# A change to a kernel

A Trainium2 kernel in raw Bass. Each change is traced through the code before it is run; then its result is given, and at the end why.

## The inputs

From the reference program:

~~~python
kernel_name = 'mk_lm_tower_d2_tok_ids4096_r4_b8214f'
~~~

The reference program's inputs, by name, type and shape:

~~~text
x: int32 [2, 1024]
L0_tok_dim_embedding: float32 [50257, 8]
L0_tok_compatibility: float32 [8, 8]
L0_attn_Wq: float32 [1024, 1024]
L0_attn_Wk: float32 [1024, 256]
L0_attn_Wv: float32 [1024, 256]
L0_attn_Wo: float32 [1024, 1024]
L0_ffn_W_base: float32 [1024, 1024]
L0_ffn_b_base: float32 [1024]
L0_ffn_W_router: float32 [8, 1024]
L0_ffn_A: float32 [8, 16, 1024]
L0_ffn_B: float32 [8, 1024, 16]
L1_attn_Wq: float32 [1024, 1024]
L1_attn_Wk: float32 [256, 1024]
L1_attn_Wv: float32 [256, 1024]
L1_attn_Wo: float32 [1024, 1024]
L1_ffn_A: float32 [8, 16, 1024]
L1_ffn_B: float32 [8, 1024, 16]
L1_ffn_Wr: float32 [8, 1024]
L1_ffn_br: float32 [8]
~~~

## The kernel

This version passes the check below. Parts that the changes do not touch are left out, as marked.

~~~python
from contextlib import ExitStack
from itertools import count
import concourse.bass as bass
from concourse import mybir
ALU = mybir.AluOpType
ACT = mybir.ActivationFunctionType
AX_X = mybir.AxisListType.X
F32 = mybir.dt.float32
BF16 = mybir.dt.bfloat16
I32 = mybir.dt.int32
U32 = mybir.dt.uint32
ds = bass.ds
P = 128
B = 2
T = 1024
D = 1024
NT = B * T // P
TT = T // P
# ... lines 19 to 22 left out
DH = D // H
HALF = DH // 2
# ... lines 25 to 30 left out
BANK = 512
C = 8
NE = 8
# ... lines 34 to 38 left out
KEEP = 128
AIM = KEEP - 3.5
# ... lines 41 to 43 left out
NS = 2 * (TT - 1)
# ... lines 45 to 48 left out
WIDE = 2.0 ** 116
ALL_KEPT = -1e17
# ... lines 51 to 72 left out
def layer_norm(nc, dve, x, stats, mv, rstd, out, gather=True):
# ... lines 74 to 92 left out
def token_map(nc, ids, embedding, compat, const, h_dram, w, w_in, w_dram, same, next_h, next_h_in, next_hn, next_hn_ready):
    with ExitStack() as ctx:
        sb = lambda n, s, d=F32: ctx.enter_context(nc.sbuf_tensor(n, s, d))
        ps = lambda n, s: ctx.enter_context(nc.psum_tensor(n, s, F32))
        sem = lambda n: ctx.enter_context(nc.semaphore(n))
# ... lines 98 to 112 left out
        ids_in, const_in, rows_in = sem("t_ids_in"), sem("t_const_in"), sem("t_rows_in")
# ... lines 114 to 117 left out
        with nc.Block() as block:
# ... lines 119 to 128 left out
            def _(sp):
                same.load(sp, const)
                sp.wait_ge(cleared, 1)
                for r in range(GROUPS):
                    sp.dma_start(cmat[:, r * DH:r * DH + C], compat).then_inc(const_in, 16)
# ... lines 134 to 145 left out
            def _(dve):
# ... lines 147 to 151 left out
                nc.vector.tensor_tensor(prob[:, :, :], rows[:, :, :], top[:, :].unsqueeze(2).to_broadcast([P, NT, C]),
                                        ALU.subtract).then_inc(shifted, 1)
# ... lines 154 to 162 left out
                for q in range(4):
                    dve.wait_ge(pT_done, q + 1)
                    nc.vector.tensor_copy(pT[:, q * BANK:(q + 1) * BANK],
                                          ps_t[:, q * BANK:(q + 1) * BANK]).then_inc(pT_ready, 1)
                for q in range(4):
                    dve.wait_ge(pc_done, q + 1)
                    nc.vector.tensor_copy(pcT[:, q * BANK:(q + 1) * BANK],
                                          ps_t[:, q * BANK:(q + 1) * BANK]).then_inc(pc_ready, 1)
# ... lines 171 to 174 left out
            def _(pe):
                pe.wait_ge(same_in, same.LOADED)
                pe.wait_ge(const_in, 16 * GROUPS)
# ... lines 178 to 209 left out
def wait_alone(eng, sem, value, met, met_value):
    if isinstance(value, int):
        eng.wait_ge(sem, value)
        return
    with eng.register(f"target_{next(NUMBERS)}") as target:
        eng.reg_mov(target, value)
        eng.wait_ge(met, met_value)
        eng.wait_ge(sem, target)
def project(nc, tag, w_in, use, same, h_dram, qk_dram, v_dram, w, h, h_in, rot, hn, hn_ready, first_normed, ahead):
    with ExitStack() as ctx:
        sb = lambda n, s, d=F32: ctx.enter_context(nc.sbuf_tensor(tag + n, s, d))
        ps = lambda n, s: ctx.enter_context(nc.psum_tensor(tag + n, s, F32))
        sem = lambda n: ctx.enter_context(nc.semaphore(tag + n))
        ident, rope, const_in = same.ident, same.rope, same.arrived
# ... lines 224 to 241 left out
        with nc.Block() as block:
            @block.sync
            def _(sp):
                def load(j, par):
                    wait_alone(sp, hn_ready, j + 1, const_in, same.LOADED)
                    h_at = j * P + 2 * P
                    sp.dma_start(h[:, par, :], h_dram[ds(h_at, P), :]).then_inc(h_in[par], 16)
                def store_v(j, par):
                    wait_alone(sp, v_ready, j + 1, const_in, same.LOADED)
# ... lines 251 to 253 left out
                def store_qk(j, par):
                    wait_alone(sp, lo_ready, j * NQ + NQ, const_in, same.LOADED)
# ... lines 256 to 268 left out
                for x in (*qk_out, *v_out):
                    sp.wait_ge(x, 16 * (TT // 2))
# ... lines 271 to 278 left out
            def _(pe):
# ... lines 280 to 315 left out
                pe.wait_ge(const_in, same.LOADED)
# ... lines 317 to 355 left out
            def _(dve):
# ... lines 357 to 365 left out
                def rotate(j, par, n):
# ... lines 367 to 382 left out
                    nc.vector.tensor_tensor(rot[:, par, a:e], rot[:, par, a:e], half[:, n, 0:e - a],
                                            ALU.add).then_inc(rope_done, 1)
                def rests(j, par):
                    for t, (a, n) in enumerate(TURNS):
                        dve.wait_ge(hi_ready, j * NQ + (t + 1))
                        nc.vector.tensor_tensor(rest[:, a:a + n], ps_qk[:, t, 0:n], qkT[:, par, a:a + n],
                                                ALU.subtract).then_inc(rest_ready, 1)
                def lows(j, par):
                    dve.drain()
                    for t, (a, n) in enumerate(TURNS):
                        dve.wait_ge(mid_ready, j * NQ + (t + 1))
                        nc.vector.tensor_tensor(qkT[:, par, 2 * QK + a:2 * QK + a + n], rest[:, a:a + n],
                                                qkT[:, par, QK + a:QK + a + n], ALU.subtract).then_inc(lo_ready, 1)
# ... lines 396 to 409 left out
                dve.wait_ge(const_in, same.LOADED)
# ... lines 411 to 422 left out
def load_queries_keys(sp, gi, q, k, qk_dram, arrived, wait=None):
# ... lines 424 to 433 left out
def load_values(sp, gi, v, v_dram, arrived, wait=None):
# ... lines 435 to 438 left out
    sp.dma_start(v, v_dram[:, ds(v_at, TT * DH)].rearrange("p (t d) -> p t d", d=DH)).then_inc(arrived, 16)
# ... lines 440 to 455 left out
        at, there = rows[f * H:(f + 1) * H, :], dram[:, b * T + f * w:b * T + (f + 1) * w]
# ... lines 457 to 462 left out
def wait_met(eng, sem, value):
    if not (isinstance(value, int) and value <= 0):
        eng.wait_ge(sem, value)
def attention(nc, same, q, k, v, group_in, qk_dram, v_dram, o_dram, ahead, behind):
# ... lines 467 to 473 left out
    WIDE = TT + 1
# ... lines 475 to 488 left out
    with ExitStack() as ctx:
        sb = lambda n, s, d=F32: ctx.enter_context(nc.sbuf_tensor("a0_" + n, s, d))
        ps = lambda n, s: ctx.enter_context(nc.psum_tensor("a0_" + n, s, F32))
        sem = lambda n: ctx.enter_context(nc.semaphore("a0_" + n))
        ident, bias_f, const_in = same.ident, same.bias, same.arrived
        ident_b, bias_b = sb("ident_b", [P, P], BF16), sb("bias_b", [P, P], BF16)
# ... lines 495 to 502 left out
        ps_s, ps_t, ps_o = ps("ps_s", [P, 2, 2 * BANK]), ps("ps_t", [P, 2, BANK]), ps("ps_o", [P, 2, BANK])
# ... lines 504 to 516 left out
        with nc.Block() as block:
            @block.sync
            def _(sp):
                ahead(sp)
                def store(gi, x, it):
                    store_turned(sp, gi, o[:, x, :], o_dram, o_out[x],
                                 lambda: wait_alone(sp, o_ready, it * UNITS + (x + 1) * UPG, const_in, same.LOADED))
                with sp.Fori(0, LOOPS - 1) as it:
                    for x in range(2):
                        store(it * 2 + x, x, it)
                        load_queries_keys(sp, it * 2 + (2 + x), q[:, x, :, :, :], k[:, x, :, :], qk_dram, group_in[x],
                                          lambda: wait_alone(sp, o_out[x], it * 16 + 16, const_in, same.LOADED))
# ... lines 529 to 535 left out
            def _(pe):
                pe.wait_ge(const_ready, 1)
                def body(at, first, last):
                    def scores(s):
                        u, i, m, mine = PLAN[s % STEPS]
                        x = u // UPG
                        if s % (STEPS // 2) == 0:
                            pe.wait_ge(group_in[x], at(LOADED, (s // STEPS + 1) * LOADED))
                        wait_met(pe, shift_ready, at(STEPS, s - 1))
                        for a, w in chunks((i + 1) * P):
                            for y in range(2):
                                nc.tensor.matmul(ps_s[:, s % 2, a:a + w], q[:, x, y, m, i * P:(i + 1) * P],
                                                 k[:, x, y, a:a + w], start=(y == 0), stop=False,
                                                 skip_group_check=True)
                        nc.tensor.matmul(ps_s[:, s % 2, i * P:(i + 1) * P], ident_b[:, :], bias_b[:, :], start=False,
                                         stop=True, skip_group_check=True).then_inc(s_done, 1)
# ... lines 552 to 598 left out
            def _(pool):
                def body(at, first, last):
                    for u in range(UNITS):
                        wait_alone(pool, inv_ready, at(UNITS, u + 1), const_in, same.LOADED)
                        nc.gpsimd.tensor_copy(inv_wide[:, u % 2, :].rearrange("p (s c) -> p s c", c=DH),
                                              inv[:, u % 2, :].unsqueeze(2).to_broadcast([P, SPU, DH])).then_inc(wide_ready, 1)
                over_pairs(pool, body)
            @block.scalar
            def _(act):
                def body(at, first, last):
                    def exps(s):
# ... lines 610 to 613 left out
                        elif not first:
# ... lines 615 to 644 left out
            def _(dve):
                dve.wait_ge(const_in, same.LOADED)
                nc.vector.tensor_copy(ident_b[:, :], ident[:, :])
                nc.vector.tensor_copy(bias_b[:, :], bias_f[:, :]).then_inc(const_ready, 1)
                def body(at, first, last):
                    def fetch(s):
                        u, i, m, mine = PLAN[s % STEPS]
                        dve.wait_ge(s_done, at(STEPS, s + 1))
                        wait_met(dve, exp_done, at(STEPS, s - 3))
                        c, w = s % 4, (i + 1) * P
                        nc.vector.tensor_scalar(x_neg[:, c, 0:w], ps_s[:, s % 2, 0:w], -1.0, None, ALU.mult, ALU.min,
                                                accum_out=shift[:, c:c + 1]).then_inc(shift_ready, 1)
# ... lines 657 to 676 left out
                    if first:
                        fetch(0)
                        fetch(1)
                    for s in range(STEPS):
                        if s + 2 < STEPS or not last:
                            fetch(s + 2)
# ... lines 683 to 691 left out
def kept_attention(nc, same, tables, const_in, q, k, v, qk_in, v_in, arena, qk_dram, v_dram, o_dram, total_dram, inv_dram,
                   first_o, first_in, first_scaled, inverted, meanwhile):
    PAIRS = B * H // 2
    PPG = G // 2
    TILES = [(m, i) for m in range(2) for i in range(TT)]
    RANKED = [(m, i) for m, i in TILES if i]
    RISING = [(m, i) for i in range(TT) for m in range(2)]
    CH = [(n, m, i, a, w) for n, (m, i, a, w) in enumerate(
        (m, i, a, w) for i in range(TT) for a, w in chunks((i + 1) * P) for m in range(2))]
# ... lines 701 to 706 stand in the diff
        sem = lambda n: ctx.enter_context(nc.semaphore("a1_" + n))
        ident, bias_f = same.ident, same.bias
        ident_b, bias_b = sb("ident_b", [P, P], BF16), sb("bias_b", [P, P], BF16)
        table, iota, bits = tables
        third = sb("third", [P, 2 * SEG])
        xs = (arena[:, 0:2 * SEG], arena[:, 2 * SEG:4 * SEG], third[:, :])
        mask = sb("mask", [P, 2 * SEG], BF16)
        probT = sb("probT", [P, 4, BANK])
# ... lines 715 to 717 left out
        top, rest = sb("top", [P, 2 * TT]), sb("rest", [P, 2 * TT])
        top_b = sb("top_b", [P, 2, 2 * TT], BF16)
        top_parts, topT = sb("top_parts", [P, 3, P]), sb("topT", [SPLITS * 2 * TT, P], BF16)
        row_of, rows = sb("row_of", [SPLITS * 2 * TT, 2 * TT, P], BF16), sb("rows", [SPLITS * 2 * TT, 2 * TT])
        stats, two = sb("stats", [P, NS, 6]), sb("two", [P, 1])
        var, var_h, tmp, rs, dev, mean2 = (sb(n, [P, NS]) for n in ("var", "var_h", "tmp", "rs", "dev", "mean2"))
        state = sb("state", [P, 2, 5, NS])
        bracket = sb("bracket", [P, 2, 2, 2, NS])
        side = sb("side", [P, 2, NS], I32)
        ends = sb("ends", [P, 2, NS])
        span, new, open_ = sb("span", [P, 2, NS]), sb("new", [P, NS]), sb("open", [P, NS], I32)
        over, equal, gap = sb("over", [P, NS]), sb("equal", [P, NS]), sb("gap", [P, NS])
        rank, nine = sb("rank", [P, NS]), sb("nine", [P, NS, 9])
        hot, pick = sb("hot", [P, NS, 8]), sb("pick", [P, 2, NS, 8])
        ties, kept_on, all_on = sb("ties", [P, NS]), sb("kept_on", [P, NS]), sb("all_on", [P, NS])
        neg = sb("neg", [P, 2 * TT])
        limit = sb("limit", [P, NS])
        fail, marked = sb("fail", [P, NS]), sb("marked", [P, 16])
        code, codeT = sb("code", [P, 32]), sb("codeT", [P, 32])
        codes, failing = sb("codes", [1, P], I32), sb("failing", [1, 1], I32)
        best, floor = sb("best", [P, 8]), sb("floor", [P, 1])
        ps_s, ps_t, ps_o = ps("ps_s", [P, 2, 2 * BANK]), ps("ps_t", [P, 2, BANK]), ps("ps_o", [P, 2 * BANK])
        const_ready, o_out = sem("const_ready"), sem("o_out")
# ... lines 741 to 751 stand in the diff
            return dict(score=s + 1 < PAIRS, search=0 <= s < PAIRS, keep=0 <= s - 1 < PAIRS, value=0 <= s - 2 < PAIRS)
        ALL = dict(score=True, search=True, keep=True, value=True)
        FIRST_LOOP, BODY = 4, 6
        LOOPS = (PAIRS - 2 - FIRST_LOOP) // BODY
        def over_slots(eng, slot):
            for s in range(-1, FIRST_LOOP):
# ... lines 758 to 763 left out
        def share(seq, part, parts):
            return seq[len(seq) * part // parts:len(seq) * (part + 1) // parts]
        with nc.Block() as block:
            @block.sync
            def _(sp):
                def load_next(g):
                    load_queries_keys(sp, g + 1, q[:, :, :, :], k[:, :, :], qk_dram, qk_in,
                                      lambda: wait_alone(sp, s_done, g * (4 * TT) + 4 * TT, const_in, 48))
                def group(g, ahead, more):
                    if ahead:
                        load_next(g + 1)
                    for y in range(PPG):
                        store_heads(sp, g, y, o, o_dram, total_dram, o_out,
                                     lambda: wait_alone(sp, o_ready, g * PPG + (y + 1), const_in, 48))
# ... lines 778 to 784 left out
                    wait_alone(sp, o_out, g * 128 + 128, const_in, 48)
# ... lines 786 to 792 left out
            @block.tensor
            def _(pe):
                pe.wait_ge(const_ready, 1)
                def slot(s, turn_of, st):
                    par, old = turn_of % 2, (turn_of - 2) % 3
                    def scores(n):
# ... lines 799 to 813 stand in the diff
                        pe.wait_ge(probT_ready, (s - 2) * TURNED + max(n, 1))
                        for c in range(0, w, P):
                            at = ps_seg(m, i) + a + c
                            nc.tensor.matmul(to[:, c:c + P], xs[old][:, at:at + P], ident[:, :], start=(c == 0), stop=False,
                                             is_transpose=True, skip_group_check=True)
                        mm = nc.tensor.matmul(to.rearrange("p (b c) -> p b c", c=P), row_of[:, m * TT + i, :],
                                              topT[:, :].unsqueeze(1).to_broadcast([SPLITS * 2 * TT, w // P, P]),
                                              start=False, stop=(i == 0), skip_group_check=True)
                        for c in range(0, w if i else 0, P):
                            at = ps_seg(m, i) + a + c
                            mm = nc.tensor.matmul(to[:, c:c + P], mask[:, at:at + P], ident_b[:, :], start=False,
                                                  stop=True, skip_group_check=True)
                        mm.then_inc(turn_done, 1)
                    def turn_top():
                        pe.wait_ge(top_ready, s)
                        if not (isinstance(s, int) and s == 1):
                            pe.wait_ge(probT_ready, (s - 1) * TURNED)
                        nc.tensor.transpose(ps_t[:, 0, 0:P], top_parts[:, (turn_of - 1) % 3, :],
                                            ident[:, :]).then_inc(turn_done, 1)
                    def values(n):
                        pe.wait_ge(probT_ready, (s - 2) * TURNED + (n + 3))
                        _, _, i, a, w = CH[n]
# ... lines 836 to 840 left out
                                                      stop=(at == i), tile_position=(0, half))
                        mm.then_inc(pv_done, 1)
                    if st["value"]:
                        if par == 0:
                            pe.wait_ge(v_in, (s - 2) * 8 + 16)
                        pe.wait_ge(mask_ready, (s - 2) * NS + NS)
# ... lines 847 to 855 stand in the diff
                                values(n - 2)
                        values(NC - 2)
# ... lines 858 to 864 stand in the diff
            def _(act):
                def slot(s, turn_of, st):
                    par, mine = turn_of % 2, turn_of % 3
                    def evac(n, m, i, a, w):
                        act.wait_ge(turn_done, (s - 2) * TURNED + (n + 2))
                        nc.scalar.activation(probT[:, n % 4, 0:w], ps_t[:, (n + 1) % 2, 0:w], ACT.Exp).then_inc(probT_ready, 1)
                    def top_evac():
                        act.wait_ge(turn_done, (s - 1) * TURNED + 1)
                        nc.scalar.copy(topT[:, :], ps_t[0:SPLITS * 2 * TT, 0, 0:P]).then_inc(probT_ready, 1)
                    EVAC_PASSES, LEFT = 3, 2
                    PER = NC // EVAC_PASSES
                    counted = [sum(2 + i for _, i in RANKED[:n] if i > 1) for n in range(NS + 1)]
                    spread = [next(n for n in range(NS) if counted[n + 1] * (PER - LEFT) >= (c + 1) * counted[NS])
                              for c in range(PER - LEFT)] + [NS - 1] * LEFT
                    after = [p * NS + n for p in range(EVAC_PASSES) for n in spread]
                    def evacs(step):
                        if st["value"]:
                            for k, c in enumerate(CH):
                                if after[k] == step:
                                    evac(*c)
                    def count(p):
                        wait_alone(act, t_ready, s * PASSES + (p + 1), const_in, 48)
                        for n, (m, i) in enumerate(RANKED):
                            at, w = ps_seg(m, i), (i + 1) * P
                            if n in SHORT:
                                if n:
                                    act.drain()
                                evacs(p * NS + n)
                                continue
                            to = last[:, at:at + w] if p == PASSES - 1 else sign[:, off(i) + P:off(i) + P + w]
                            ins = nc.scalar.activation(to, xs[mine][:, at:at + w], ACT.Sign, scale=-1.0, saturate=False,
                                                       bias=state[:, par, 0, n:n + 1], accum_out=state[:, par, 3, n:n + 1])
                            if n < NS - 1:
                                evacs(p * NS + n)
                        ins.then_inc(signs_done, 1)
                        evacs(p * NS + NS - 1)
                    for p in range(PASSES):
                        if st["search"]:
                            count(p)
                        else:
                            for n in range(NS):
                                evacs(p * NS + n)
                        if p == EVAC_PASSES and st["keep"]:
                            top_evac()
                over_slots(act, slot)
            @block.gpsimd
            def _(pool):
                pool.wait_ge(const_in, 48)
# ... lines 913 to 964 stand in the diff
                        nc.gpsimd.tensor_scalar(neg[:, :], top[:, :], -1.0, 0.0, ALU.mult, ALU.add)
                        pool.drain()
                        nc.gpsimd.tensor_copy(top_b[:, 0, :], neg[:, :])
                        pool.drain()
                        nc.gpsimd.tensor_copy(hi, top_b[:, 0, :])
                        nc.gpsimd.tensor_tensor(rest[:, :], neg[:, :], top_b[:, 0, :], ALU.subtract)
                        pool.drain()
                        nc.gpsimd.tensor_copy(top_b[:, 1, :], rest[:, :])
                        pool.drain()
# ... lines 974 to 980 stand in the diff
            @block.vector
            def _(dve):
                dve.wait_ge(same.arrived, same.LOADED)
                dve.wait_ge(const_in, 48)
                nc.vector.tensor_copy(ident_b[:, :], ident[:, :])
                nc.vector.tensor_copy(bias_b[:, :], bias_f[:, :]).then_inc(const_ready, 1)
                nc.vector.memset(code[:, :], 0.0)
                nc.vector.memset(floor[:, :], MASKED)
                nc.vector.memset(marked[:, :], 0.0)
# ... lines 990 to 992 left out
                of = [ident[0:SPLITS * 2 * TT, c * 2 * TT:(c + 1) * 2 * TT] for c in range(SPLITS)]
                nc.vector.tensor_tensor(rows[:, :], of[0], of[1], ALU.add)
                dve.drain()
                nc.vector.tensor_tensor(rows[:, :], rows[:, :], of[2], ALU.add)
                dve.drain()
                nc.vector.tensor_copy(row_of[:, :, :], rows[:, :].unsqueeze(2).to_broadcast([SPLITS * 2 * TT, 2 * TT, P]))
                quantile, per_sign, aim = (table[:, k_, :] for k_ in range(3))
# ... lines 1000 to 1002 left out
                for z in range(2):
                    for c in (2, 4):
                        nc.vector.tensor_copy(state[:, z, c, :], aim)
                def slot(s, turn_of, st):
                    par, y = turn_of % 2, 1 - turn_of % 2
                    new_x, now_x, old_x = xs[(turn_of + 1) % 3], xs[turn_of % 3], xs[(turn_of - 1) % 3]
                    t, miss = state[:, par, 0, :], state[:, par, 1, :]
                    def count_short(p):
                        dve.drain()
                        for n in SHORT:
                            m, i = RANKED[n]
                            at = ps_seg(m, i)
                            short, tn = now_x[:, at:at + SHORT_W], state[:, par, 0, n:n + 1]
                            if p < PASSES - 1:
                                nc.vector.scalar_tensor_tensor(out=sign[:, m * SHORT_W:(m + 1) * SHORT_W], in0=short, scalar=tn,
                                                               in1=two[:, :].to_broadcast([P, SHORT_W]), op0=ALU.is_lt,
                                                               op1=ALU.mult, saturate=False,
                                                               accum_out=state[:, par, 3, n:n + 1])
                            else:
                                nc.vector.tensor_scalar(last[:, at:at + SHORT_W], short, tn, 0.5, ALU.is_lt, ALU.subtract,
                                                        saturate=False)
                    def gather(n, z):
                        m, i = RANKED[n]
                        at = ps_seg(m, i)
                        step = 1 if i == 1 else 2 if i < 4 else 4
                        nc.vector.bn_stats(stats[:, n, :], new_x[:, at:at + i * P:step])
                    def start(z):
                        t0 = state[:, z, 0, :]
                        dve.drain()
                        nc.vector.scalar_tensor_tensor(out=var[:, :], in0=stats[:, :, 2], scalar=1e-20, in1=stats[:, :, 5],
                                                       op0=ALU.add, op1=ALU.add)
                        nc.vector.tensor_tensor(mean2[:, :], stats[:, :, 1], stats[:, :, 4], ALU.add)
# ... lines 1035 to 1043 left out
                        nc.vector.scalar_tensor_tensor(out=t0, in0=mean2[:, :], scalar=0.5, in1=tmp[:, :], op0=ALU.mult,
                                                       op1=ALU.add).then_inc(t_ready, 1)
                        nc.vector.tensor_tensor(dev[:, :], dev[:, :], per_sign, ALU.mult)
                        dve.drain()
                        for end, way in ((0, 1), (1, -1)):
                            nc.vector.scalar_tensor_tensor(out=bracket[:, z, end, 0, :], in0=dev[:, :],
                                                           scalar=way * 2 * REACH, in1=t0, op0=ALU.mult, op1=ALU.add)
                    def narrow(p):
# ... lines 1052 to 1054 left out
                        nc.vector.tensor_tensor(miss, state[:, par, 3, :], aim, ALU.subtract)
                        nc.vector.tensor_tensor(side[:, :, :], state[:, par, 3:5, :], state[:, par, 2:4, :], ALU.is_lt)
# ... lines 1057 to 1059 left out
                        nc.vector.copy_predicated(bracket[:, par, :, :, :], side[:, :, :].unsqueeze(2).to_broadcast([P, 2, 2, NS]),
                                                  state[:, par, 0:2, :].unsqueeze(1).to_broadcast([P, 2, 2, NS]))
                        nc.vector.tensor_tensor(gap[:, :], miss, miss, ALU.mult)
                        if p == 0:
# ... lines 1064 to 1066 left out
                            nc.vector.tensor_tensor(new[:, :], new[:, :], t, ALU.add)
                        else:
                            dve.drain()
                            nc.vector.tensor_tensor(span[:, :, :], low, bracket[:, par, 1, :, :], ALU.subtract)
# ... lines 1071 to 1077 left out
                            nc.vector.tensor_tensor(new[:, :], low[:, 0, :], new[:, :], ALU.subtract)
                        dve.drain()
                        nc.vector.copy_predicated(t, open_[:, :], new[:, :]).then_inc(t_ready, 1)
                    def rank_steps(n, r):
                        m, i = RANKED[n]
                        at, w = ps_seg(m, i), (i + 1) * P
                        return (
                            lambda: nc.vector.scalar_tensor_tensor(out=below[:, r, 0:w], in0=last[:, at:at + w],
                                                                   scalar=2 * WIDE if n in SHORT else WIDE, in1=old_x[:, at:at + w], op0=ALU.mult,
                                                                   op1=ALU.min, accum_out=over[:, n:n + 1]),
                            lambda: nc.vector.max(nine[:, n, 1:9], below[:, r, 0:w]),
                        )
                    def rank_some(mine):
                        todo = [rank_steps(n, k % 2) for k, n in enumerate(mine)]
                        for c in range(len(mine) + 1 if todo else 0):
                            for d in (1, 0):
                                if 0 <= c - d < len(mine):
                                    todo[c - d][d]()
                            dve.drain()
                    def any_failing():
                        nc.vector.transpose(codeT[:, :], code[:, :])
# ... lines 1099 to 1104 left out
                    def select_exactly(n):
                        m, i = RANKED[n]
# ... lines 1107 to 1110 left out
                        with dve.Fori(0, KEEP // 8):
# ... lines 1112 to 1117 left out
                        nc.vector.memset(limit[:, n:n + 1], ALL_KEPT)
                        dve.drain()
                        nc.vector.copy_predicated(old_x[:, at:at + w], lost, floor[:, :].to_broadcast([P, w]))
                        dve.drain()
                    def mark(r):
                        m, i = RANKED[r]
                        at, w = ps_seg(m, i), (i + 1) * P
                        return nc.vector.tensor_scalar(mask[:, at:at + w], old_x[:, at:at + w], limit[:, r:r + 1], MASKED,
                                                       ALU.is_lt, ALU.mult)
                    def fetch(n):
# ... lines 1128 to 1134 stand in the diff
                        if not (isinstance(s, int) and s == 2):
                            dve.wait_ge(o_out, (s - 2) * 64)
                        nc.vector.tensor_copy(o[:, :], ps_o[:, :]).then_inc(o_ready, 1)
                    def scale_first():
                        dve.wait_ge(first_in, 16 * (1 + G))
                        nc.vector.tensor_tensor(first_o, first_o, first_inv[:, :], ALU.mult).then_inc(first_scaled, 1)
                    def exact_where_needed():
                        dve.reg_load(which, failing[:, :])
                        with dve.If_ne(which, 0):
                            for k in (64, 32, 16, 8, 4, 2, 1):
                                nc.vector.tensor_tensor(codes[:, 0:k], codes[:, 0:k], codes[:, k:2 * k], ALU.bitwise_or)
                                dve.drain()
                            dve.reg_load(which, codes[:, 0:1])
                            for n in range(NS):
# ... lines 1149 to 1196 stand in the diff
                        if p == 4:
                            dve.drain()
                        if p == 4 and st["score"]:
                            for n in by_row[NS - 4:]:
                                gather(n, y)
                            start(y)
                    for p in range(PASSES):
                        part(p)
                        if p == 3 and isinstance(s, int) and s == PAIRS + 1:
                            scale_first()
                        if st["search"] and p < PASSES - 1:
                            narrow(p)
                            dve.drain()
                    if isinstance(s, int) and s == PAIRS:
# ... lines 1211 to 1214 left out
def mixture(nc, tag, w_in, use, wo, base, bT, bias, base_in, rest_in, ar_dram, const, same, h_dram, o_dram, out_dram, turned, o, h, o_in, h_in, ahead, behind):
    top2 = True
    AR = ER + NE
    with ExitStack() as ctx:
        sb = lambda n, s, d=F32: ctx.enter_context(nc.sbuf_tensor(tag + n, s, d))
        ps = lambda n, s: ctx.enter_context(nc.psum_tensor(tag + n, s, F32))
        sem = lambda n: ctx.enter_context(nc.semaphore(tag + n))
        ident, const_in = same.ident, same.arrived
        iota = sb("iota", [P, NE])
# ... lines 1224 to 1233 left out
        expd, best, at, at_f = sb("expd", [P, NE]), sb("best", [P, 8]), sb("at", [P, 8], U32), sb("at_f", [P, 2])
        part = sb("part", [P, 2])
        ps_wo, ps_y, ps_t = ps("ps_wo", [P, D]), ps("ps_y", [P, D]), ps("ps_t", [P, D])
        ps_a, ps_l = ps("ps_a", [P, BANK]), ps("ps_l", [P, BANK])
# ... lines 1238 to 1243 left out
        with nc.Block() as block:
            @block.sync
            def _(sp):
# ... lines 1247 to 1252 left out
                sp.dma_start(iota[:, :], const["iota"][:, 0:NE]).then_inc(rest_in, 16)
                sp.dma_start(ar[:, :, :], ar_dram.rearrange("(k p) n -> p k n", p=P)).then_inc(rest_in, 16)
                ahead(sp)
                def store(j, par, at):
                    wait_alone(sp, y_ready, j + 1, const_in, same.LOADED)
                    sp.dma_start(out_dram[ds(at, P), :],
                                 y[:, par, :]).then_inc(y_out[par], 16)
                def step(j, par):
                    next_at, at = j * P + 2 * P, j * P
                    if turned:
                        wait_alone(sp, wo_done, j * 2 + 2, const_in, same.LOADED)
                    else:
                        wait_alone(sp, oT_done, j + 1, const_in, same.LOADED)
# ... lines 1266 to 1279 left out
            def _(pe):
                def out_transposes(j, par):
                    pe.wait_ge(o_in[par], (j - par) * 8 + 16)
                    if not (isinstance(j, int) and j == 0):
# ... lines 1284 to 1354 left out
                pe.wait_ge(const_in, same.LOADED)
# ... lines 1356 to 1397 left out
            def _(dve):
# ... lines 1399 to 1452 left out
                def finish(j, par):
# ... lines 1454 to 1459 left out
                    nc.vector.tensor_tensor(y[:, par, :], ps_y[:, :], h[:, par, :], ALU.add).then_inc(y_ready, 1)
# ... lines 1461 to 1470 left out
def last_mixture(nc, tag, w_in, use, wo, first_o, scaled, total_dram, inv_dram, inverted, same, ar_dram, b_dram, bias_dram, const, h_dram, o_dram, out_dram, turned):
    AR = ER + NE
    RING = 4
    with ExitStack() as ctx:
        sb = lambda n, s, d=F32: ctx.enter_context(nc.sbuf_tensor(tag + n, s, d))
        ps = lambda n, s: ctx.enter_context(nc.psum_tensor(tag + n, s, F32))
        sem = lambda n: ctx.enter_context(nc.semaphore(tag + n))
        ident, const_in = same.ident, same.arrived
# ... lines 1479 to 1500 left out
        with nc.Block() as block:
# ... lines 1502 to 1537 left out
            def _(pe):
# ... lines 1539 to 1590 left out
                pe.wait_ge(const_in, same.LOADED)
# ... lines 1592 to 1647 left out
            def _(dve):
                def residual(j):
                    dve.wait_ge(h_in[j % RING], landed(j))
                    x = h[:, j % RING, :]
                    for n, (a, w) in enumerate(chunks(D)):
                        dve.wait_ge(wo_done, j * 2 + (n + 1))
                        nc.vector.tensor_tensor(x[:, a:a + w], ps_wo[:, a:a + w], x[:, a:a + w],
                                                ALU.add).then_inc(added, 1)
# ... lines 1656 to 1676 left out
                def finish(j):
# ... lines 1678 to 1680 left out
                    nc.vector.tensor_tensor(y[:, j % 2, :], ps_y[:, :], h[:, j % RING, :], ALU.add).then_inc(y_ready, 1)
# ... lines 1682 to 1699 left out
def constants():
# ... lines 1701 to 1712 left out
    share = np.clip(1 - AIM / keys, 0.02, 0.98)
# ... lines 1714 to 1721 left out
    aim = np.where(tile == 1, 2 * columns, columns) - 2 * AIM
    search = np.stack([z / np.sqrt(samples), -0.5 / slope / np.sqrt(samples), aim], axis=1)
    search = search.reshape(P, 3 * NS).astype(np.float32)
    iota = np.broadcast_to(np.arange(16, dtype=np.float32), (P, 16))
# ... lines 1726 to 1728 left out
def build(nc, t, out, const):
# ... lines 1730 to 1734 left out
    with ExitStack() as ctx:
        sem = lambda n: ctx.enter_context(nc.semaphore(n))
# ... lines 1737 to 1848 left out
~~~

## The check

Each version is built for the chip and then run in the instruction-level simulator with its race detector on. The run must end, and the outputs must be finite and agree with the reference within bounds. A version can fail by a data race, a semaphore race, a deadlock, NaN or inf, wrong values, a read of memory that it has not written, or a refusal by the build. The simulator fills memory that was never written with NaN and refuses most reads of bytes that still belong to an earlier tile.

## Change 1, to the kernel above

~~~diff
--- before.py
+++ after.py
@@ -701,6 +701,7 @@
     NC = len(CH)
     SHORT = [n for n, (m, i) in enumerate(RANKED) if i == 1]
     SHORT_W = 2 * P
+    RANKS = TT - 1
     with ExitStack() as ctx:
         sb = lambda n, s, d=F32: ctx.enter_context(nc.sbuf_tensor("a1_" + n, s, d))
         ps = lambda n, s: ctx.enter_context(nc.psum_tensor("a1_" + n, s, F32))
@@ -741,11 +742,17 @@
         s_done, x_ready = sem("s_done"), sem("x_ready")
         t_ready, signs_done = sem("t_ready"), sem("signs_done")
         top_ready, mask_ready = sem("top_ready"), sem("mask_ready")
-        ranked, chosen = sem("ranked"), sem("chosen")
+        ranked, chosen, told = sem("ranked"), sem("chosen"), sem("told")
         turn_done, probT_ready, pv_done, o_ready = sem("turn_done"), sem("probT_ready"), sem("pv_done"), sem("o_ready")
         TURNED, LOADED = NC + 1, 16 * 4
-        EARLY, FIRST, HALF = 16, 6, 6
+        HALF, NARROW = 6, TT
+        EARLY = {16: range(0, 4), 20: range(4, NARROW)}
+        wide_turned = 2 + max(n for n, m, i, a, w in CH if i < HALF + 1)
         half_turned = 2 + max(n for n, m, i, a, w in CH if i < HALF)
+        def score(n):
+            if n < NARROW:
+                return ps_s[:, n % 4 // 2, n % 2 * BANK:(n % 2 + 1) * BANK]
+            return ps_s[:, n % 2, :]
         def ps_seg(m, i):
             return m * SEG + off(i)
         def stages(s):
@@ -799,15 +806,16 @@
                         m, i = RISING[n]
                         if n == 0 and (1 - par) == 0:
                             pe.wait_ge(qk_in, (s + 1) * 128 + 256)
-                        if not (isinstance(s, int) and s < 0 and n < 2):
-                            pe.wait_ge(x_ready, (s + 1) * (2 * TT) + (n - 1))
+                        freed = n - 3 if n < NARROW else (NARROW - 2, NARROW)[n - NARROW] if n < NARROW + 2 else n - 1
+                        if not (isinstance(s, int) and s < 0 and freed <= 0):
+                            pe.wait_ge(x_ready, (s + 1) * (2 * TT) + freed)
                         head = ((1 - par) * 2) + m
                         for a, w in chunks((i + 1) * P):
                             for y in range(2):
-                                nc.tensor.matmul(ps_s[:, n % 2, a:a + w], q[:, y, head, i * P:(i + 1) * P],
+                                nc.tensor.matmul(score(n)[:, a:a + w], q[:, y, head, i * P:(i + 1) * P],
                                                  k[:, y, a:a + w], start=(y == 0), stop=False,
                                                  skip_group_check=True)
-                        nc.tensor.matmul(ps_s[:, n % 2, i * P:(i + 1) * P], ident_b[:, :], bias_b[:, :], start=False,
+                        nc.tensor.matmul(score(n)[:, i * P:(i + 1) * P], ident_b[:, :], bias_b[:, :], start=False,
                                          stop=True, skip_group_check=True).then_inc(s_done, 1)
                     def turn(n, m, i, a, w):
                         to = ps_t[:, (n + 1) % 2, 0:w]
@@ -847,9 +855,9 @@
                         if not (isinstance(s, int) and s == 2):
                             pe.wait_ge(o_ready, s - 2)
                         for n in range(0, NC, 2):
-                            if EARLY <= n < EARLY + FIRST and st["score"]:
-                                scores(n - EARLY)
-                                scores(n - EARLY + 1)
+                            if st["score"]:
+                                for early in EARLY.get(n, ()):
+                                    scores(early)
                             turn(*CH[n])
                             turn(*CH[n + 1])
                             if n:
@@ -858,7 +866,7 @@
                     if st["keep"]:
                         turn_top()
                     if st["score"]:
-                        for n in range(FIRST if st["value"] else 0, 2 * TT):
+                        for n in range(NARROW if st["value"] else 0, 2 * TT):
                             scores(n)
                 over_slots(pe, slot)
             @block.scalar
@@ -913,52 +921,53 @@
                 aim = table[:, 2, :]
                 def slot(s, turn_of, st):
                     y = 1 - turn_of % 2
-                    def choose():
-                        off_aim = state[:, y, 1, :]
-                        wait_alone(pool, ranked, s, const_in, 48)
-                        nc.gpsimd.tensor_scalar(state[:, y, 3, SHORT[0]:SHORT[1] + 1:SHORT[1] - SHORT[0]],
-                                                over[:, SHORT[0]:SHORT[1] + 1:SHORT[1] - SHORT[0]], 2 / WIDE, 2.0 * SHORT_W,
-                                                ALU.mult, ALU.add)
-                        nc.gpsimd.tensor_scalar(equal[:, :], over[:, :], 2.0 / WIDE, 0.0, ALU.mult, ALU.add)
-                        nc.gpsimd.tensor_copy(nine[:, :, 0], state[:, y, 0, :])
+                    def choose(m):
+                        own, short = slice(m * RANKS, (m + 1) * RANKS), slice(SHORT[m], SHORT[m] + 1)
+                        t_, count_, off_aim = state[:, y, 0, own], state[:, y, 3, own], state[:, y, 1, own]
+                        near, hot_, equal_, fail_ = nine[:, own, :], hot[:, own, :], equal[:, own], fail[:, own]
+                        wait_alone(pool, ranked, s * 2 + (m - 1), const_in, 48)
+                        nc.gpsimd.tensor_scalar(state[:, y, 3, short], over[:, short], 2 / WIDE, 2.0 * SHORT_W, ALU.mult, ALU.add)
+                        nc.gpsimd.tensor_scalar(equal_, over[:, own], 2.0 / WIDE, 0.0, ALU.mult, ALU.add)
+                        nc.gpsimd.tensor_copy(near[:, :, 0], t_)
                         pool.drain()
-                        nc.gpsimd.tensor_tensor(off_aim, state[:, y, 3, :], aim, ALU.subtract)
+                        nc.gpsimd.tensor_tensor(off_aim, count_, aim[:, own], ALU.subtract)
                         pool.drain()
-                        nc.gpsimd.tensor_scalar(rank[:, :], off_aim, 0.5, KEEP - AIM, ALU.mult, ALU.add)
-                        nc.gpsimd.tensor_tensor(equal[:, :], equal[:, :], off_aim, ALU.subtract)
+                        nc.gpsimd.tensor_scalar(rank[:, own], off_aim, 0.5, KEEP - AIM, ALU.mult, ALU.add)
+                        nc.gpsimd.tensor_tensor(equal_, equal_, off_aim, ALU.subtract)
                         pool.drain()
-                        nc.gpsimd.tensor_tensor(hot[:, :, :], iota[:, :].unsqueeze(1).to_broadcast([P, NS, 8]),
-                                                rank[:, :].unsqueeze(2).to_broadcast([P, NS, 8]), ALU.subtract)
-                        nc.gpsimd.tensor_scalar(ties[:, :], equal[:, :], 0.5 - 2 * AIM, 1.0, ALU.is_ge, ALU.mult)
+                        nc.gpsimd.tensor_tensor(hot_, iota[:, :].unsqueeze(1).to_broadcast([P, RANKS, 8]),
+                                                rank[:, own].unsqueeze(2).to_broadcast([P, RANKS, 8]), ALU.subtract)
+                        nc.gpsimd.tensor_scalar(ties[:, own], equal_, 0.5 - 2 * AIM, 1.0, ALU.is_ge, ALU.mult)
                         pool.drain()
-                        nc.gpsimd.tensor_scalar(hot[:, :, :], hot[:, :, :], 0.0, 1.0, ALU.is_equal, ALU.mult)
+                        nc.gpsimd.tensor_scalar(hot_, hot_, 0.0, 1.0, ALU.is_equal, ALU.mult)
                         pool.drain()
                         for x in range(2):
-                            nc.gpsimd.tensor_tensor(pick[:, x, :, :], hot[:, :, :], nine[:, :, x:x + 8], ALU.mult)
+                            nc.gpsimd.tensor_tensor(pick[:, x, own, :], hot_, near[:, :, x:x + 8], ALU.mult)
                         pool.drain()
                         for w in (4, 2, 1):
-                            nc.gpsimd.tensor_tensor(pick[:, :, :, 0:w], pick[:, :, :, 0:w], pick[:, :, :, w:2 * w], ALU.add)
+                            nc.gpsimd.tensor_tensor(pick[:, :, own, 0:w], pick[:, :, own, 0:w], pick[:, :, own, w:2 * w], ALU.add)
                             pool.drain()
-                        nc.gpsimd.tensor_tensor(fail[:, :], pick[:, 1, :, 0], pick[:, 0, :, 0], ALU.subtract)
+                        nc.gpsimd.tensor_tensor(fail_, pick[:, 1, own, 0], pick[:, 0, own, 0], ALU.subtract)
                         pool.drain()
-                        nc.gpsimd.tensor_scalar(fail[:, :], fail[:, :], 0.0, 1.0, ALU.is_ge, ALU.mult)
+                        nc.gpsimd.tensor_scalar(fail_, fail_, 0.0, 1.0, ALU.is_ge, ALU.mult)
                         pool.drain()
-                        nc.gpsimd.tensor_tensor(fail[:, :], fail[:, :], ties[:, :], ALU.add)
+                        nc.gpsimd.tensor_tensor(fail_, fail_, ties[:, own], ALU.add)
                         pool.drain()
-                        nc.gpsimd.tensor_scalar(fail[:, :], fail[:, :], 0.5, 1.0, ALU.is_ge, ALU.mult)
+                        nc.gpsimd.tensor_scalar(fail_, fail_, 0.5, 1.0, ALU.is_ge, ALU.mult)
                         pool.drain()
-                        nc.gpsimd.tensor_scalar(kept_on[:, :], fail[:, :], -1.0, 1.0, ALU.mult, ALU.add)
-                        nc.gpsimd.tensor_scalar(all_on[:, :], fail[:, :], ALL_KEPT, 0.0, ALU.mult, ALU.add)
+                        nc.gpsimd.tensor_scalar(kept_on[:, own], fail_, -1.0, 1.0, ALU.mult, ALU.add)
+                        nc.gpsimd.tensor_scalar(all_on[:, own], fail_, ALL_KEPT, 0.0, ALU.mult, ALU.add)
+                        pool.drain()
+                        nc.gpsimd.tensor_tensor(kept_on[:, own], kept_on[:, own], pick[:, 0, own, 0], ALU.mult)
+                        pool.drain()
+                        nc.gpsimd.tensor_tensor(limit[:, own], kept_on[:, own], all_on[:, own], ALU.add).then_inc(chosen, 1)
+                    def tell_failing():
                         nc.gpsimd.tensor_tensor(marked[:, 0:NS], fail[:, :], bits[:, :], ALU.mult)
                         pool.drain()
-                        nc.gpsimd.tensor_tensor(kept_on[:, :], kept_on[:, :], pick[:, 0, :, 0], ALU.mult)
-                        nc.gpsimd.tensor_tensor(marked[:, 0:8], marked[:, 0:8], marked[:, 8:16], ALU.add)
-                        pool.drain()
-                        nc.gpsimd.tensor_tensor(limit[:, :], kept_on[:, :], all_on[:, :], ALU.add)
-                        for w in (4, 2):
+                        for w in (8, 4, 2):
                             nc.gpsimd.tensor_tensor(marked[:, 0:w], marked[:, 0:w], marked[:, w:2 * w], ALU.add)
                             pool.drain()
-                        nc.gpsimd.tensor_tensor(code[:, 0:1], marked[:, 0:1], marked[:, 1:2], ALU.add).then_inc(chosen, 1)
+                        nc.gpsimd.tensor_tensor(code[:, 0:1], marked[:, 0:1], marked[:, 1:2], ALU.add).then_inc(told, 1)
                     def split_top():
                         hi, mid, lo = (top_parts[:, (turn_of + 1) % 3, c * 2 * TT:(c + 1) * 2 * TT] for c in range(SPLITS))
                         wait_alone(pool, x_ready, (s + 2) * (2 * TT), const_in, 48)
@@ -974,7 +983,9 @@
                         nc.gpsimd.tensor_copy(mid, top_b[:, 1, :])
                         nc.gpsimd.tensor_tensor(lo, rest[:, :], top_b[:, 1, :], ALU.subtract).then_inc(top_ready, 1)
                     if st["keep"]:
-                        choose()
+                        choose(0)
+                        choose(1)
+                        tell_failing()
                     if st["score"]:
                         split_top()
                 over_slots(pool, slot)
@@ -1128,7 +1139,7 @@
                         m, i = RISING[n]
                         at, w = ps_seg(m, i), (i + 1) * P
                         dve.wait_ge(s_done, (s + 1) * (2 * TT) + (n + 1))
-                        nc.vector.tensor_scalar(new_x[:, at:at + w], ps_s[:, n % 2, 0:w], 1.0, None, ALU.mult, ALU.max,
+                        nc.vector.tensor_scalar(new_x[:, at:at + w], score(n)[:, 0:w], 1.0, None, ALU.mult, ALU.max,
                                                 accum_out=top[:, m * TT + i:m * TT + i + 1]).then_inc(x_ready, 1)
                     def output():
                         dve.wait_ge(pv_done, (s - 2) * (NC // 2) + NC // 2)
@@ -1149,48 +1160,65 @@
                                 dve.reg_alu(this, which, 1 << n, ALU.bitwise_and)
                                 with dve.If_ne(this, 0):
                                     select_exactly(n)
-                                    if n in KEEPS[2]:
+                                    if n in KEEPS[0] or n in KEEPS[1][0:2]:
                                         mark(n)
                                 dve.nop()
                         dve.nop()
                         dve.drain()
-                    RANKS = [range(0, TT), range(TT, NS), (), (), ()]
+                    RANKED_IN = [range(0, RANKS), range(RANKS, NS)]
                     by_row = [RANKED.index(r) for r in RISING if r[1]]
-                    KEEPS = [(), (), by_row[:2 * HALF - 2], by_row[2 * HALF - 2:], ()]
-                    FETCHES = [(), (), range(0, FIRST), range(FIRST, 12), range(12, 2 * TT)]
-                    GATHERS = [(), (), (), by_row[0:4], by_row[4:NS - 4]]
+                    KEEPS = [n for n in range(NS) if RANKED[n][1] < HALF], [n for n in by_row if RANKED[n][1] >= HALF]
+                    AT_ONCE, MORE, LATE = range(0, 4), range(4, 6), range(12, 2 * TT)
+                    REST = range(MORE[-1] + 1, LATE[0])
                     def part(p):
                         if st["search"]:
                             count_short(p)
                         if st["keep"]:
                             if p == 0:
                                 wait_alone(dve, signs_done, s * PASSES, const_in, 48)
-                            rank_some(RANKS[p])
-                            if p == 1:
+                            if p < 2:
+                                rank_some(RANKED_IN[p])
                                 dve.sem_inc(ranked, 1)
-                        keeps, fetches = KEEPS[p] if st["keep"] else (), FETCHES[p] if st["score"] else ()
-                        gathers = GATHERS[p] if st["score"] else ()
                         if p in (2, 3) and st["value"]:
                             dve.wait_ge(turn_done, (s - 2) * TURNED + (half_turned if p == 2 else TURNED))
                         if p == 2:
-                            if st["score"] and not (isinstance(s, int) and s < 0):
-                                dve.wait_ge(top_ready, s + 1)
-                            for n in fetches:
-                                fetch(n)
-                            if keeps:
-                                dve.wait_ge(chosen, s)
+                            if st["score"]:
+                                if not (isinstance(s, int) and s < 0):
+                                    dve.wait_ge(top_ready, s + 1)
+                                for n in AT_ONCE:
+                                    fetch(n)
+                            if st["keep"]:
+                                for r in KEEPS[0]:
+                                    if r in SHORT:
+                                        dve.wait_ge(chosen, s * 2 + (RANKED[r][0] - 1))
+                                    mark(r).then_inc(mask_ready, 1)
+                                dve.wait_ge(told, s)
                                 any_failing()
-                            for r in keeps:
-                                mark(r).then_inc(mask_ready, 1)
-                            if keeps:
+                            if st["score"]:
+                                for n in MORE:
+                                    fetch(n)
+                            if st["keep"]:
+                                if st["value"]:
+                                    dve.wait_ge(turn_done, (s - 2) * TURNED + wide_turned)
+                                for r in KEEPS[1][0:2]:
+                                    mark(r).then_inc(mask_ready, 1)
                                 exact_where_needed()
                             dve.drain()
-                        elif p > 2:
-                            for r in keeps:
-                                mark(r).then_inc(mask_ready, 1)
-                            for k, n in enumerate(fetches):
+                        if p == 3:
+                            if st["keep"]:
+                                for r in KEEPS[1][2:]:
+                                    mark(r).then_inc(mask_ready, 1)
+                            if st["score"]:
+                                for k, n in enumerate(REST):
+                                    if k == 4:
+                                        dve.drain()
+                                    fetch(n)
+                                    for g in share(by_row[0:6], k, len(REST)):
+                                        gather(g, y)
+                        if p == 4 and st["score"]:
+                            for k, n in enumerate(LATE):
                                 fetch(n)
-                                for g in share(gathers, k, len(fetches)):
+                                for g in share(by_row[6:NS - 4], k, len(LATE)):
                                     gather(g, y)
                         if p == 3 and st["value"]:
                             output()
~~~

### Trace

1. Hunks in order.
 - `RANKS = TT - 1` is 7.
 - A new semaphore `told` is added. `EARLY` becomes a dict, with `NARROW` = 8 and a new `wide_turned`. `score(n)` picks one PSUM bank of `ps_s` for n < 8 and a pair of banks otherwise.
 - PE `scores`: the `x_ready` target becomes `freed`, and the destination becomes `score(n)`.
 - PE slot: scores 0..3 are issued at n = 16 and 4..7 at n = 20. The tail starts at 8 when "value" holds, else at 0.
 - Pool: `choose` is split per m, and `tell_failing` is separated from it.
 - DVE: `fetch` reads `score(n)`, and marks, fetches and gathers are rearranged over passes 2 to 4.

2. Constants. TT = 8 and NS = 14. `RANKED[n]` is (n // 7, n % 7 + 1), so `SHORT` = [0, 7]. `RISING[n]` is (n % 2, n // 2), 16 entries. `CH` has one chunk per m for i ≤ 3 and two for i ≥ 4, so NC = 8 + 16 = 24 and TURNED = 25. `ps_s` is [P, 2, 1024] fp32, which is four banks 0..3.

3. Shapes of `score(n)`. For n < 8, i ≤ 3 and the width is at most 512, exactly one bank, number n % 4. For n ≥ 8, even n takes banks 0 and 1, and odd n takes banks 2 and 3. Score 15 has i = 7 and w = 1024, filling both of its banks. No access runs out of bounds.

4. Frees inside one slot. Narrow n reuses the bank of n - 4, which needs n - 3 fetches; `freed = n - 3` gives that. Score 8 takes banks 0 and 1, last used by 4 and 5, so 6 fetches; `NARROW - 2` is 6. Score 9 takes banks 2 and 3, last used by 6 and 7, so 8 fetches; `NARROW` is 8. Score 10 follows 8 and needs 9, which `n - 1` gives. These all match.

5. Frees across a slot boundary. Which fetch frees bank 0 for score 0 of the next slot? Score 14 of the previous slot occupied banks 0 and 1, so 15 of its fetches must be done: base - 1, where base = (s+1)*16. Scores 0 and 1 need base - 1; scores 2 and 3 follow score 15 in banks 2 and 3 and need base. The code waits for base - 3, base - 2, base - 1 and base. Scores 0, 1 and 2 are therefore each one or two short. The removed wait `(s + 1) * (2 * TT) + (n - 1)` gave score 0 exactly base - 1 and score 1 base.

6. Does another wait cover this when "value" holds? Scores 0..3 come before turn(16), after turn(15), which waited `probT_ready` ≥ (s-2)*25 + 15. One top evacuation and earlier slots account for (s-2)*25 + 1, so 14 evacuations of slot s have run. The ACT queue runs those after `count(0)` waits `t_ready` ≥ s*PASSES + 1. That increment comes from `start(y)` in pass 4 of the previous DVE slot, after the `LATE` fetches 12..15, with a `dve.drain()` first. The chain fetch 15, `t_ready`, ACT, `probT_ready`, PE closes the steady slots.

7. Slots without "value": s = -1, 0, 1. At s = -1 no earlier scores exist and skipping `freed <= 0` is harmless. At s = 0, "keep" and "value" are false, so PE goes straight to `range(0, 16)`. par is 0 if turn_of follows s, so the `qk_in` wait is not taken. Even if it were, it orders a load and not fetches 14 or 15. The waits of PE until then are: score 14 of slot -1, `x_ready` ≥ 13; score 15, `x_ready` ≥ 14; score 0 of slot 0, `x_ready` ≥ 13; score 1, ≥ 14; score 2, ≥ 15.

8. Follow the bytes at s = 0. Score 0 writes bank 0 knowing only that fetches 0..13 finished. Fetch 14, `tensor_scalar(new_x..., score(n)[:, 0:w]...)` with w = 1024, reads banks 0 and 1 and raises `x_ready` to 15. Nothing makes PE wait for 15 before scores 0 and 1. Score 2 waits for 15 and writes bank 2, while fetch 15 reads banks 2 and 3 until `x_ready` reaches 16. After score 15, only six short matmuls of scores 0 and 1 separate PE from score 2, while fetch 15 starts only once score 15 has finished and streams 1024 fp32 PSUM elements at about one per cycle. Overlap in time is likely as well as unordered. The Trainium skill's PSUM page says a TensorE write and a VectorE read in the same bank and quadrant are not arbitrated and raise a collision.

9. Could `s_done` or `top_ready` close it? `s_done` runs from PE to DVE, the wrong way. The DVE wait `top_ready` ≥ s + 1 holds back DVE, not PE. At s = 1, `turn_top` waits `top_ready` ≥ 1, which covers slot -1 only, and the probT wait is skipped for s == 1. So slot 1 has the same gap against slot 0's fetches. The body of `over_slots` is left out; it would have to hold an unseen PE wait to change this.

10. Deadlock around the early scores. `turn_done` for turn n is (s-2)*25 + n + 2. `half_turned` is 2 + 15 = 17, reached before scores 0..3. `wide_turned` is 2 + 19 = 21, reached before scores 4..7. Scores 4..7 need `x_ready` 1..4, supplied by `AT_ONCE`, before `MORE` fetches 4 and 5. No cycle appears.

11. Pool split. `ranked` rises twice per keep slot; at s = 1, `choose(0)` waits 1 and `choose(1)` waits 2. `chosen` targets are 1 for r = 0 and 2 for r = 7, and `told` is 1. `KEEPS` holds 10 + 4 marks, 14 = NS. The m = 0 slices of `over`, `nine` and `limit` are disjoint from the m = 1 ranks that DVE still writes. `tell_failing` folds 16 columns with drains, and the columns above 14 were zeroed at the start. Nothing reads wrongly here.

12. Weighing. The Pool and mark changes hold, and steady slots are covered indirectly. The fill slots 0 and 1 have PE overwriting `ps_s` banks that fetches 14 and 15 may still be reading, because `freed` ignores that the previous slot ended in pairs of banks. The forecast is a PSUM race between PE and DVE, first met at slot 0.

Verdict before the run: it fails with a data race (chance of passing: 6 in 100).

### Result

The version failed with a data race.

~~~text
PsumBankConflict: PSUM bank conflict (core 0): PE WRITE(a1_ps_s) and the earlier DVE READ(a1_ps_s) both use PSUM bank 0, partitions 0-31, and nothing orders them: the earlier instruction is DVE instruction #2748 and engine PE is only synchronized with DVE instructions through #2746.
Prior Instruction I-19737 : DVE TensorScalarPtr wait:S[a1_s_done]>=15 out=[dt.float32@arena_set+3584:[[18432, 128], [1, 1024]], dt.float32@a1_top_set+7:[[16, 128], [1, 1]]] in=[dt.float32@a1_ps_s_set:[[2048, 128], [1, 1024]], 1] op0=AluOpType.mult reverse0=False op1=AluOpType.max reverse1=False apply_transpose=False is_tensor_scalar_addr=False is_scalar_tensor_tensor=False is_tensor_tensor_scan=False negate_second_output=False  update:S[a1_x_ready]++1
Current Instruction I-10538 :  PE Matmult wait:S[a1_x_ready]>=13 out=[dt.float32@a1_ps_s_set:[[2048, 128], [1, 128]]] in=[dt.bfloat16@k1_set:[[2048, 128], [1, 128]], dt.bfloat16@q1_set+2048:[[8192, 128], [1, 128]]] start_tensor_calc=True stop_tensor_calc=False tile_size=(128, 128) tile_position=(0, 0) 
~~~

## Trying a fix

Step 5 found this. The PE Matmult waiting `a1_x_ready` >= 13 is score 0 of slot 0; the DVE read waiting `a1_s_done` >= 15 is fetch 14 of slot -1, in bank 0. `freed` must be -1, -1, 0, 0 for scores 0 to 3.

~~~diff
--- before.py
+++ after.py
@@ -807,5 +807,5 @@
                         if n == 0 and (1 - par) == 0:
                             pe.wait_ge(qk_in, (s + 1) * 128 + 256)
-                        freed = n - 3 if n < NARROW else (NARROW - 2, NARROW)[n - NARROW] if n < NARROW + 2 else n - 1
+                        freed = max(n - 3, n // 2 - 1) if n < NARROW else (NARROW - 2, NARROW)[n - NARROW] if n < NARROW + 2 else n - 1
                         if not (isinstance(s, int) and s < 0 and freed <= 0):
                             pe.wait_ge(x_ready, (s + 1) * (2 * TT) + freed)
~~~

For n = 0 to 7 the patched `freed` is -1, -1, 0, 0, 1, 2, 3, 4, so scores 0 and 1 wait for fetch 14 of the previous slot, and scores 2 and 3 for fetch 15. At s = -1 the first four still skip the wait. Those fetches themselves wait only for scores already issued, so a cycle is unlikely. The remaining risk is a second fault in the rearranged marks or in a left-out line, such as those of `any_failing`. Chance of passing: 80 in 100.

The patched version passed the check.

The run confirms that the patched version passes; it was not run on a chip. The patch cures the fault: scores 0 to 3 now wait for the last readers of their banks. The narrow banks, early scores and Pool split all stay. It gives up only what the fault allowed: scores 0 and 1 starting before fetch 14 has ended, and score 2 before fetch 15 has ended. One expression mends scores 0 to 2, and the target of score 3 was already right; slot 1 and score 2 were not tested apart.

## Why change 1 failed

The message reports a PE write and a DVE read of one bank and quadrant that nothing orders. The Trainium skill's PSUM page says that such accesses are not arbitrated, and that colliding reads mostly return wrong data. Before the change, the wait for `(s + 1) * (2 * TT) + (n - 1)` held score 0 behind fetch 14 and score 1 behind fetch 15. A chip would likely be harmed, because at most score 15 stands on PE between the start of that read and the overwrite (not run).

The trace in hindsight. The forecast was right. Step 5 decided it, by setting the waits in the code against those that the previous slot's layout needs; steps 7 and 8 then named the very pair. Step 7 made par depend on turn_of following s; the message's q offset of 2048 is head 2, so par is 0 and the `qk_in` wait is indeed absent. Step 9 left the body of `over_slots` open; the result shows that it holds no closing wait before this score. The same gap at slot 1, and score 2 against fetch 15, were never reported by a run of their own; the patched version's targets close both. Its pass also fits steps 10 and 11, which found no fault in the early scores and the Pool split.

To carry over. When a ring of buffers changes its layout partway through a slot, work out the free count of the first uses after the wrap from the layout that the previous slot ended in, and test it in the fill slots where waits of other stages are absent.
